# Division of the softmax running-sum additions between the Vector and GpSimd engines, and the waits of the GpSimd additions

A Trainium2 kernel in raw Bass, reviewed for correctness before it was run.

## The reference

~~~python
import numpy as np
import jax
import jax.numpy as jnp
def _softmax(x, axis=-1):
    return jax.nn.softmax(x, axis=axis)
def _gelu(x):
    return jax.nn.gelu(x, approximate=True)
def _silu(x):
    return jax.nn.silu(x)
def _sigmoid(x):
    return jax.nn.sigmoid(x)
def _layernorm(x, axis=-1, eps=1e-05):
    m = jnp.mean(x, axis=axis, keepdims=True)
    v = jnp.var(x, axis=axis, keepdims=True)
    return (x - m) / jnp.sqrt(v + eps)
def _scatter_add(tgt, idx, src, axis=0):
    return tgt.at[idx].add(src)
def _segment_sum(src, seg, n):
    return jax.ops.segment_sum(src, seg, n)
kernel_name = 'mk_adaln_d1_jaxref_r8_47fcbb'
def setup_inputs(seed: int=0):
    np.random.seed(seed)
    _w = jnp.asarray
    def _L0_attn_setup():
        import math
        import jax, jax.numpy as jnp
        import numpy as np
        H = 32
        NOPE = 64
        ROPE = 64
        VD = 128
        QHD = NOPE + ROPE
        KVR = 32
        EPS = 1e-06
        def _yarn_cos_sin(seq_len, dim=ROPE, base=10000.0, factor=128.0, beta_fast=32.0, beta_slow=1.0, orig_max=1024, mscale=1.0, mscale_all_dim=1.0):
            def corr_dim(r):
                return dim * math.log(orig_max / (r * 2 * math.pi)) / (2 * math.log(base))
            low = max(math.floor(corr_dim(beta_fast)), 0)
            high = min(math.ceil(corr_dim(beta_slow)), dim - 1)
            hi = high + 0.001 if low == high else float(high)
            ramp = np.clip((np.arange(dim // 2, dtype=np.float32) - low) / (hi - low), 0.0, 1.0)
            inv_freq_mask = 1.0 - ramp
            freq_extra = 1.0 / base ** (np.arange(0, dim, 2, dtype=np.float32) / dim)
            freq_inter = freq_extra / factor
            inv_freq = freq_inter * (1.0 - inv_freq_mask) + freq_extra * inv_freq_mask
            t = np.arange(seq_len, dtype=np.float32)
            freqs = np.outer(t, inv_freq)
            emb = np.concatenate([freqs, freqs], axis=-1)
            def gm(s, m):
                return 1.0 if s <= 1 else 0.1 * m * math.log(s) + 1.0
            ms = gm(factor, mscale) / gm(factor, mscale_all_dim)
            return (jnp.asarray(np.cos(emb) * ms), jnp.asarray(np.sin(emb) * ms))
        def _rmsnorm(x, w, eps=EPS):
            var = jnp.mean(jnp.square(x), axis=-1, keepdims=True)
            return x * jax.lax.rsqrt(var + eps) * w
        def _deinterleave(x):
            d = x.shape[-1]
            x = x.reshape(*x.shape[:-1], d // 2, 2)
            return jnp.concatenate([x[..., 0], x[..., 1]], axis=-1)
        def _rotate_half(x):
            d = x.shape[-1] // 2
            return jnp.concatenate([-x[..., d:], x[..., :d]], axis=-1)
        def _apply_rope(x, cos, sin):
            return x * cos + _rotate_half(x) * sin
        key = jax.random.key(seed)
        ks = jax.random.split(key, 6)
        B, S, D = (1, 256, 512)
        std = 0.02
        return {'x': jax.random.normal(ks[0], (B, S, D), dtype=jnp.float32), 'wq_a': jax.random.normal(ks[1], (128, D), dtype=jnp.float32) * std, 'q_a_ln_w': jnp.ones((128,), dtype=jnp.float32), 'wq_b': jax.random.normal(ks[2], (H * QHD, 128), dtype=jnp.float32) * std, 'wkv_a': jax.random.normal(ks[3], (KVR + ROPE, D), dtype=jnp.float32) * std, 'kv_a_ln_w': jnp.ones((KVR,), dtype=jnp.float32), 'wkv_b': jax.random.normal(ks[4], (H * (NOPE + VD), KVR), dtype=jnp.float32) * std, 'wo': jax.random.normal(ks[5], (D, H * VD), dtype=jnp.float32) * std}
    _L0_attn_in = _L0_attn_setup()
    def _L0_ffn_setup():
        import jax, jax.numpy as jnp
        import numpy as np
        B, S, D, I = (4, 256, 512, 1376)
        def _dequant_matmul(x, w_int8, scale):
            w = w_int8.astype(x.dtype)
            return jnp.einsum('bsd,od->bso', x, w) * scale
        key = jax.random.key(seed)
        ks = jax.random.split(key, 7)
        x = jax.random.normal(ks[0], (B, S, D), dtype=jnp.float32)
        gate_w = jax.random.randint(ks[1], (I, D), -127, 128, dtype=jnp.int32)
        up_w = jax.random.randint(ks[2], (I, D), -127, 128, dtype=jnp.int32)
        down_w = jax.random.randint(ks[3], (D, I), -127, 128, dtype=jnp.int32)
        gate_s = jax.random.uniform(ks[4], (1,), dtype=jnp.float32) * 0.01 + 0.001
        up_s = jax.random.uniform(ks[5], (1,), dtype=jnp.float32) * 0.01 + 0.001
        down_s = jax.random.uniform(ks[6], (1,), dtype=jnp.float32) * 0.01 + 0.001
        return {'x': x, 'gate_w': gate_w, 'gate_s': gate_s, 'up_w': up_w, 'up_s': up_s, 'down_w': down_w, 'down_s': down_s}
    _L0_ffn_in = _L0_ffn_setup()
    _L0_c = _w((lambda *s: np.random.randn(*s).astype(np.float32) * 0.05)(1, 512))
    _L0_wmod = _w((lambda *s: np.random.randn(*s).astype(np.float32) * 0.05)(512, 6 * 512) * 512 ** (-0.5))
    _d = {'L0_attn_x': _L0_attn_in['x'], 'L0_attn_wq_a': _L0_attn_in['wq_a'], 'L0_attn_q_a_ln_w': _L0_attn_in['q_a_ln_w'], 'L0_attn_wq_b': _L0_attn_in['wq_b'], 'L0_attn_wkv_a': _L0_attn_in['wkv_a'], 'L0_attn_kv_a_ln_w': _L0_attn_in['kv_a_ln_w'], 'L0_attn_wkv_b': _L0_attn_in['wkv_b'], 'L0_attn_wo': _L0_attn_in['wo'], 'L0_ffn_gate_w': _L0_ffn_in['gate_w'], 'L0_ffn_gate_s': _L0_ffn_in['gate_s'], 'L0_ffn_up_w': _L0_ffn_in['up_w'], 'L0_ffn_up_s': _L0_ffn_in['up_s'], 'L0_ffn_down_w': _L0_ffn_in['down_w'], 'L0_ffn_down_s': _L0_ffn_in['down_s'], 'L0_c': _L0_c, 'L0_wmod': _L0_wmod}
    _x0 = _d['L0_attn_x']
    _d['L0_attn_x'] = jax.random.normal(jax.random.fold_in(jax.random.key(seed), 1), (1, 1024, 512), dtype=_x0.dtype)
    del _x0
    return _d
def reference(L0_attn_x, L0_attn_wq_a, L0_attn_q_a_ln_w, L0_attn_wq_b, L0_attn_wkv_a, L0_attn_kv_a_ln_w, L0_attn_wkv_b, L0_attn_wo, L0_ffn_gate_w, L0_ffn_gate_s, L0_ffn_up_w, L0_ffn_up_s, L0_ffn_down_w, L0_ffn_down_s, L0_c, L0_wmod):
    def _L0_attn_ref(x, wq_a, q_a_ln_w, wq_b, wkv_a, kv_a_ln_w, wkv_b, wo):
        import math
        import jax, jax.numpy as jnp
        import numpy as np
        H = 32
        NOPE = 64
        ROPE = 64
        VD = 128
        QHD = NOPE + ROPE
        KVR = 32
        EPS = 1e-06
        def _yarn_cos_sin(seq_len, dim=ROPE, base=10000.0, factor=128.0, beta_fast=32.0, beta_slow=1.0, orig_max=1024, mscale=1.0, mscale_all_dim=1.0):
            def corr_dim(r):
                return dim * math.log(orig_max / (r * 2 * math.pi)) / (2 * math.log(base))
            low = max(math.floor(corr_dim(beta_fast)), 0)
            high = min(math.ceil(corr_dim(beta_slow)), dim - 1)
            hi = high + 0.001 if low == high else float(high)
            ramp = np.clip((np.arange(dim // 2, dtype=np.float32) - low) / (hi - low), 0.0, 1.0)
            inv_freq_mask = 1.0 - ramp
            freq_extra = 1.0 / base ** (np.arange(0, dim, 2, dtype=np.float32) / dim)
            freq_inter = freq_extra / factor
            inv_freq = freq_inter * (1.0 - inv_freq_mask) + freq_extra * inv_freq_mask
            t = np.arange(seq_len, dtype=np.float32)
            freqs = np.outer(t, inv_freq)
            emb = np.concatenate([freqs, freqs], axis=-1)
            def gm(s, m):
                return 1.0 if s <= 1 else 0.1 * m * math.log(s) + 1.0
            ms = gm(factor, mscale) / gm(factor, mscale_all_dim)
            return (jnp.asarray(np.cos(emb) * ms), jnp.asarray(np.sin(emb) * ms))
        def _rmsnorm(x, w, eps=EPS):
            var = jnp.mean(jnp.square(x), axis=-1, keepdims=True)
            return x * jax.lax.rsqrt(var + eps) * w
        def _deinterleave(x):
            d = x.shape[-1]
            x = x.reshape(*x.shape[:-1], d // 2, 2)
            return jnp.concatenate([x[..., 0], x[..., 1]], axis=-1)
        def _rotate_half(x):
            d = x.shape[-1] // 2
            return jnp.concatenate([-x[..., d:], x[..., :d]], axis=-1)
        def _apply_rope(x, cos, sin):
            return x * cos + _rotate_half(x) * sin
        B, S, D = x.shape
        m = 0.1 * 1.0 * math.log(128.0) + 1.0
        softmax_scale = QHD ** (-0.5) * m * m
        q = _rmsnorm(x @ wq_a.T, q_a_ln_w) @ wq_b.T
        q = q.reshape(B, S, H, QHD)
        q_nope, q_pe = (q[..., :NOPE], q[..., NOPE:])
        ckv_kpe = x @ wkv_a.T
        ckv, k_pe = (ckv_kpe[..., :KVR], ckv_kpe[..., KVR:])
        kv = _rmsnorm(ckv, kv_a_ln_w) @ wkv_b.T
        kv = kv.reshape(B, S, H, NOPE + VD)
        k_nope, v = (kv[..., :NOPE], kv[..., NOPE:])
        cos, sin = _yarn_cos_sin(S)
        q_pe = _apply_rope(_deinterleave(q_pe), cos[None, :, None, :], sin[None, :, None, :])
        k_pe = _apply_rope(_deinterleave(k_pe), cos[None, :, :], sin[None, :, :])
        q_full = jnp.concatenate([q_nope, q_pe], axis=-1)
        k_full = jnp.concatenate([k_nope, jnp.broadcast_to(k_pe[:, :, None, :], (B, S, H, ROPE))], axis=-1)
        scores = jnp.einsum('bqhd,bkhd->bhqk', q_full, k_full) * softmax_scale
        causal = jnp.tril(jnp.ones((S, S), dtype=bool))
        scores = jnp.where(causal[None, None], scores, jnp.finfo(scores.dtype).min)
        attn = jax.nn.softmax(scores, axis=-1)
        out = jnp.einsum('bhqk,bkhd->bqhd', attn, v).reshape(B, S, H * VD)
        return out @ wo.T
    def _L0_ffn_ref(x, gate_w, gate_s, up_w, up_s, down_w, down_s):
        import jax, jax.numpy as jnp
        import numpy as np
        B, S, D, I = (4, 256, 512, 1376)
        def _dequant_matmul(x, w_int8, scale):
            w = w_int8.astype(x.dtype)
            return jnp.einsum('bsd,od->bso', x, w) * scale
        gate = jax.nn.silu(_dequant_matmul(x, gate_w, gate_s))
        up = _dequant_matmul(x, up_w, up_s)
        out = _dequant_matmul(gate * up, down_w, down_s)
        return out.astype(x.dtype)
    x = L0_attn_x
    mod = (_silu(L0_c) @ L0_wmod).reshape(L0_c.shape[0], 6, 1, -1)
    sa, ca, ga, sb, cb, gb = (mod[:, 0], mod[:, 1], mod[:, 2], mod[:, 3], mod[:, 4], mod[:, 5])
    ga = (2 * (ga >= 0) - 1) * jnp.maximum(jnp.abs(ga), 0.25)
    gb = (2 * (gb >= 0) - 1) * jnp.maximum(jnp.abs(gb), 0.25)
    h = _layernorm(x, axis=-1) * (1 + ca) + sa
    x = x + ga * _L0_attn_ref(h, L0_attn_wq_a, L0_attn_q_a_ln_w, L0_attn_wq_b, L0_attn_wkv_a, L0_attn_kv_a_ln_w, L0_attn_wkv_b, L0_attn_wo)
    h = _layernorm(x, axis=-1) * (1 + cb) + sb
    x = x + gb * _L0_ffn_ref(h, L0_ffn_gate_w, L0_ffn_gate_s, L0_ffn_up_w, L0_ffn_up_s, L0_ffn_down_w, L0_ffn_down_s)
    return x
_drawn_inputs = setup_inputs
def setup_inputs(seed=0):
    import zlib
    import numpy as np
    out = dict(_drawn_inputs(seed))
    spreads = {'L0_attn_q_a_ln_w': (1.0, 0.6), 'L0_attn_kv_a_ln_w': (1.0, 0.6)}
    factors = {'L0_attn_wq_a': 8.0,
     'L0_attn_wq_b': 8.0,
     'L0_attn_wkv_a': 8.0,
     'L0_attn_wkv_b': 8.0,
     'L0_attn_wo': 8.0}
    for name, (base, spread) in spreads.items():
        noise = np.random.default_rng([zlib.crc32(name.encode()), seed]).standard_normal(out[name].shape)
        drawn = base * np.exp(spread * noise) if base else spread * noise
        out[name] = jnp.asarray(drawn.astype(out[name].dtype))
    for name, factor in factors.items():
        out[name] = (out[name] * factor).astype(out[name].dtype)
    return out
~~~

## The kernel before

This version passed the check below.

Parts that the change does not touch are left out, as marked.

~~~python
import concourse.bass as bass
from concourse import mybir
from concourse.alu_op_type import AluOpType as ALU
from contextlib import ExitStack
import math
import numpy as np
F32 = mybir.dt.float32
F32R = mybir.dt.float32r
BF16 = mybir.dt.bfloat16
I32 = mybir.dt.int32
ACT = mybir.ActivationFunctionType
AX = mybir.AxisListType
P = 128
S, D, H = 1024, 512, 32
R, L, HALF = 128, 32, 32
NOPE, VD = 64, 128
I = 1376
G, HG = 8, 4
KR = 2 * HALF + L
MASK_ROWS = P - KR - 1
KD = D // P
NS = S // P
QB = 512
NQB = S // QB
NC, IT = I // P, I % P
NCH = NC + 1
EPS_RMS, EPS_LN = 1e-6, 1e-5
FLOOR = 0.25
MASKED = -1e30
STEPS = [(qb, kt) for qb in range(NQB) for kt in range((qb + 1) * QB // P)]
NSTEP = len(STEPS)
ADDS = [s for s in range(NSTEP) if STEPS[s][1] > 0]
NADD = len(ADDS)
ROWS = R + KR + 2 * HALF
KV = R + 2 * HALF
COLUMN_PARTS, ROW_PARTS = [1, 0, 4, 3], [2, 5]
PARTS = [(qt, kt) for qt in range(NS) for kt in range(qt + 1)]
HANDED = (1,)
def is_diagonal(k):
    return PARTS[k][0] == PARTS[k][1]
def mask_levels():
    sizes = [4] * (MASK_ROWS - 3) + [5] * 3
    starts = [sum(sizes[:n]) for n in range(len(sizes))]
    assert sum(sizes) == P - 1
    return list(zip(starts, sizes))
def mask_rows():
    k = np.zeros((2, L, P), np.float32)
    q = np.zeros((2, L, P), np.float32)
    for n, (start, size) in enumerate(mask_levels()):
        hide, keep, near = (20, 32, 4) if size == 4 else (16, 23, 0)
        row, at = 1 + n, 0
        for i in range(size):
            if i > 0:
                at += hide + (keep if i % 2 == 0 else near)
            q[0, row, start + i] = -2.0 ** (hide - at)
            if i % 2 == 0:
                q[1, row, start + i] = -2.0 ** (hide - at)
            else:
                k[0, row, start + 1 + i:] = 2.0 ** at
            k[1, row, start + 1 + i:] = 2.0 ** at
    k[1, 0] = 1.0
    return np.concatenate([k, q]).transpose(1, 0, 2)
def softmax_scale():
    m = 0.1 * math.log(128.0) + 1.0
    return (NOPE + 2 * HALF) ** -0.5 * m * m
def width(s):
    qb, kt = STEPS[s]
    return min(QB, (qb + 1) * QB - kt * P)
def add_is_narrow(s):
    return width(s) <= 2 * P
def units_of(s):
    return width(s) // P
def first_tile(s):
    return (STEPS[s][0] + 1) * QB // P - units_of(s)
ORDER = sorted(range(NSTEP), key=lambda s: (STEPS[s][0], min(s, max(n for n in range(NSTEP) if STEPS[n][0] == STEPS[s][0]) - 1),
                                            units_of(s)))
EXPS = [(s, i, min(2, units_of(s) - i)) for s in ORDER for i in range(0, units_of(s), 2)]
NEXP = len(EXPS)
FIRST_EXP = [min(e for e in range(NEXP) if EXPS[e][0] == s) for s in range(NSTEP)]
LAST_EXP = [max(e for e in range(NEXP) if EXPS[e][0] == s) for s in range(NSTEP)]
DIAGONALS = [s for s in range(NSTEP) if first_tile(s) == STEPS[s][1]]
UNITS = [(s, i) for s in ORDER for i in range(units_of(s))]
NUNIT = len(UNITS)
LATE_VALUES = LATE_SUMS = (NSTEP - 2, NSTEP - 1)
WIDE_ADDS = [s for s in ADDS if not add_is_narrow(s)]
NARROW_ADDS = [s for s in ADDS if add_is_narrow(s)]
SHARED = [(s, s + 1) if units_of(s) == 2 else (s,) for s in ADDS if units_of(s) > 1]
SLOTS = 3
def slot_uses():
    uses, last, turn = {}, {}, 0
    for w in range(G):
        for n, steps in enumerate(SHARED):
            slot = turn % SLOTS if w < G - 1 else n % 2
            turn += 1
            column = 0
            for s in steps:
                uses[w, s] = (slot, column, last.get(slot))
                column += width(s)
            last[slot] = (w, steps[-1])
    return uses
USES = slot_uses()
def blocks_of(qb):
    return (qb + 1) * QB // P
class Signals:
    def __init__(self, sem):
        self.c, self.crow, self.small, self.rope, self.tables, self.wa = (
            sem("c_loaded"), sem("c_rows_loaded"), sem("small_loaded"), sem("rope_loaded"), sem("tables_loaded"), sem("wa_loaded"))
        self.x = [sem(f"x_tile{st}") for st in range(NS)]
        self.wm = [sem(f"wmod{n}_loaded") for n in range(6)]
        self.w, self.xr, self.wv = sem("weights_loaded"), sem("x_reloaded"), sem("wv_loaded")
        self.wo = [sem("wo_even_loaded"), sem("wo_odd_loaded")]
        self.const, self.one, self.silu, self.silur, self.scb = (
            sem("constants"), sem("bias_row"), sem("silu_c"), sem("silu_rows"), sem("scb"))
        self.lnq, self.bias = sem("lnq_scaled"), sem("projection_bias")
        self.m, self.mc, self.tw = sem("bias_products"), sem("mod_columns"), sem("shift_twice")
        self.mv, self.sq, self.rs, self.xn = sem("moments"), sem("roots"), sem("rstd"), sem("x_normal")
        self.wah, self.wal = sem("wa_high"), sem("wa_low")
        self.tr, self.hi, self.lo = sem("h_turned"), sem("h_high"), sem("h_low")
        self.pj, self.ss, self.rt, self.inv = sem("projected"), sem("squares"), sem("rms_roots"), sem("rms_inverse")
        self.rk, self.vr = sem("key_products"), sem("values_kept")
        self.cr, self.kr, self.t2 = sem("latents_read"), sem("key_made"), sem("latents_turned")
        self.qh, self.ql = sem("latents_high"), sem("latents_low")
        self.wf, self.wh, self.wl = sem("w_folded"), sem("w_high"), sem("w_low")
        self.side, self.free = sem("side_filled"), [sem(f"bank{b}_free") for b in RINGS[1]]
        self.rp = sem("rotary_products")
        self.re, self.th, self.lh, self.tl = sem("rotated"), sem("rot_high"), sem("latent_high"), sem("rot_low")
        self.q = [[sem(f"q_half{hf}_sent{h}") for h in range(HG)] for hf in range(2)]
        self.qr = [sem("first_rests0_sent"), sem("first_rests1_sent")]
        self.nm, self.nd = sem("maxima_joined"), sem("maxima_sent")
        self.gp, self.gcp = sem("gate_products"), sem("gates_copied")
        self.mask = sem("more_constants")
        self.mr, self.mm, self.mk, self.mq = (
            sem("mask_rows_loaded"), sem("mask_rows_made"), sem("mask_rows_even_sent"),
            [sem("mask_rows_odd_high_sent"), sem("mask_rows_odd_low_sent")])
        self.sc, self.p, self.pv = sem("scores"), sem("weights"), sem("values")
        self.ad = sem("added")
        self.o, self.rd, self.no = sem("values_copied"), sem("sums_inverted"), sem("values_normal")
        self.mh, self.gt = sem("fold_high"), sem("gate_floor")
        self.ah, self.al, self.y, self.yr, self.yg = (
            sem("attn_high"), sem("attn_low"), sem("products"), sem("products_gated"), sem("residual"))
        self.mv2, self.sq2, self.rs2, self.xn2 = sem("moments2"), sem("roots2"), sem("rstd2"), sem("x_normal2")
        self.tr2, self.full2, self.hi2, self.lo2 = sem("h2_turned"), sem("h2_full"), sem("h2_high"), sem("h2_low")
        self.fw = [sem("gates_even_loaded"), sem("gates_odd_loaded")]
        self.fd = [sem("down_even_loaded"), sem("down_odd_loaded")]
        self.fh, self.fl, self.fdh, self.fdl = sem("ffn_high"), sem("ffn_low"), sem("down_high"), sem("down_low")
        self.fg, self.fu, self.fsg, self.fhid = sem("gate"), sem("up"), sem("silu_gate"), sem("hidden")
        self.hh, self.hl = sem("hidden_high"), sem("hidden_low")
        self.y2, self.yr2, self.ot = sem("down"), sem("down_gated"), sem("out_tile")
        self.oh = sem("out_half")
        self.st = [sem("stored_even"), sem("stored_odd")]
class Memory:
    def __init__(self, nc):
        self.nc = nc
        self.at = 16512
        take = self.take
        self.ident = take("ident", [P, P])
        self.ones = take("ones", [P, L])
        self.gate_a = take("gate_a", [P, D])
        self.gate_b = take("gate_b", [P, D])
        self.lnq = take("lnq", [P, 1])
        self.cT = take("cT", [P, KD])
        self.silu_c = take("silu_c", [P, KD])
        self.ffn_s = take("ffn_s", [P, 3])
        self.mod_col = take("mod_col", [P, 4, KD])
        self.eps = take("eps", [P, 2])
        self.stats = take("stats", [P, NS, 6])
        self.shift = take("shift", [P, NS])
        self.mv = take("mv", [P, NS, 2])
        self.rstd = take("rstd", [P, NS])
        queries = self.at
        self.Q = take("Q", [P, 2, 2, NQB, HG, QB], F32R)
        self.TQ = take("TQ", [P, 3, 2, S], F32R)
        wide = self.at
        self.wide = take("wide", [P, NC, S])
        rest = self.at
        self.KH = take("KH", [P, S], F32R)
        self.KL = take("KL", [P, S], F32R)
        self.V = take("V", [P, NS, L])
        late = self.at
        self.QNH = take("QNH", [P, S], F32R)
        self.QNL = take("QNL", [P, S], F32R)
        self.sin = take("sin", [P, S])
        self.cos = take("cos", [P, S])
        big = self.at
        self.PR = take("PR", [P, 3, HG, QB])
        self.RD = take("RD", [P, QB])
        self.inverse = take("inverse", [P, QB // L])
        rotated = self.at
        self.RT = take("RT", [P, 4, 512])
        self.MX = take("MX", [P, NS, 2, HG, NS // 2, P // L])
        loaded = self.at
        self.WP = take("WP", [P, 2 * P])
        self.WN = take("WN", [P, HG // 2, R])
        self.WK = take("WK", [P, HG // 2, 2 * L])
        self.WF = take("WF", [P, 3 * P])
        self.WH = take("WH", [P, 3 * P], F32R)
        self.WL = take("WL", [P, 3 * P], F32R)
        self.at = max(self.at, loaded + 4 * 4 * D)
        folded_end = self.at
        self.NM = take("NM", [P, L], F32R)
        self.identb = take("identb", [P, P], BF16)
        self.c_rows = take("c_rows", [P, D])
        self.NMj = take("NMj", [P, 2, HG, NS // 2, P // L])
        self.at = wide
        self.WA = take("WA", [P, KD, ROWS])
        self.WAH = take("WAH", [P, KD, ROWS], F32R)
        self.WAL = take("WAL", [P, KD, ROWS], F32R)
        self.bias = take("bias", [P, ROWS], F32R)
        self.oner = take("oner", [P, P], F32R)
        self.twice = take("twice", [P, KD, P])
        self.rope_k = take("rope_k", [P, NS, 2, 2 * HALF])
        self.lnkv = take("lnkv", [P, L])
        self.squares = take("squares", [P, 2, R + L])
        self.ms = take("ms", [P, 2, 2])
        self.rms = take("rms", [P, 2, 2])
        self.qn = take("qn", [P, 2, R])
        self.rot = take("rot", [P, 2, 2, 2 * HALF])
        self.key = take("key", [P, 2, KR])
        low_early = take("low_early", [P, NS // 2, KD, P], F32R)
        self.mask_raw = take("mask_raw", [P, 2 * 2, P])
# ... lines 221 to 291 left out
    def slot(self, w, s):
        qb, kt = STEPS[s]
        if kt == 0:
            return self.SUM[qb]
        slot, column, _ = USES[w, s]
# ... lines 297 to 300 left out
        else:
            whole = self.TQ[:, 0].bitcast(F32).rearrange("p l (n q) -> p (l n) q", q=QB)
        return whole[:, :, column:column + width(s)]
    def out_of(self, g, qb):
        return self.attn[:, g, qb * QB:(qb + 1) * QB]
STAGE = [
# ... lines 307 to 311 left out
LAST = [
# ... lines 313 to 351 left out
TABLES = [stage_table(w) for w in range(G)]
FIRST_FOLDS = [("w", 0)]
FIRST_QUERIES = [[(kind, 0, hf) for kind in ("even", "odd", "lat", "low", "split")] for hf in range(2)]
FIRST_QUERIES[1].remove(("low", 0, 1))
FIRST_QUERIES[1].insert(3, ("w", 1))
MOD_STEPS = [("modstep", 0, n, k) for n in range(2) for k in range(KD)]
INPUT_STEPS = {2: FIRST_FOLDS, NS - 3: FIRST_QUERIES[0][0:2], NS - 2: FIRST_QUERIES[0][2:5],
               NS - 1: [("rest", 0, 0)] + MOD_STEPS[0:1], NS: MOD_STEPS[1:2]}
FIRST_MAXIMA = MOD_STEPS[2:3]
MOD_PIECES = dict(zip((6, 12, 17, 21, 25), ([step] for step in MOD_STEPS[3:])))
MOD_PIECES.update({8: [("modrow", 0, 0)], 30: [("modrow", 0, 1)]})
LOW_PIECES = {0: [("low", 0, 1)], 14: [("low", 1, 0)], len(PARTS) - 1: [("lat", 1, 1)]}
HANDED_PIECES = {3: [("even", 1, 0)], 7: [("odd", 1, 0)], 11: [("lat", 1, 0), ("sum", 1, 0)], 14: [("split", 1, 0)],
# ... lines 365 to 371 left out
BANKED = ("w", "even", "odd", "lat", "part", "rows", "den", "fold")
RINGS = ((5, 6, 7), (3, 4, 5, 6, 7))
FIRST_BANK = 3
# ... lines 375 to 381 left out
TURN = side_turns()
# ... lines 383 to 392 left out
BANKS = side_banks()
# ... lines 394 to 403 left out
def sp_program(nc, t, out, M, S_):
# ... lines 405 to 518 left out
    for m in range(2, G):
        load_wo(m)
        if m == G - 1:
            third = max((w, s) for w, s in USES if USES[w, s][0] == 2)
            sp.wait_ge(S_.pv, NSTEP * third[0] + third[1] + 1)
            sp.wait_ge(S_.ad, NADD * third[0] + ADDS.index(third[1]) + 1)
            sp.dma_start(M.x1, t["x"].rearrange("(n p) d -> p n d", p=P)).then_inc(S_.xr, 16)
    sp.wait_ge(S_.mc, 2 + 2 * KD)
# ... lines 527 to 544 left out
def pe_program(nc, M, PS, S_):
# ... lines 546 to 620 left out
    def maxima_part(g, k):
        qt, kt = PARTS[k]
        f, rows = qt // 4, P if is_diagonal(k) else KR
        bank = side_bank(TURN[("part", g, k)])
        if kt == 0 and qt % 4 == 0:
            for h in range(HG):
                pe.wait_ge(S_.q[f][h], 16 * (g + 1))
        if k == 0 and g == 0:
            pe.wait_ge(S_.mk, 64)
        if k == 0 and g == 1:
            pe.wait_ge(S_.mq[0], 16)
        pe.matmul(bank, M.KH[0:rows, kt * P:(kt + 1) * P], M.Q[0:rows, g % 2, 0, f, :, qt % 4 * P:(qt % 4 + 1) * P],
                  start=True, stop=True).then_inc(S_.side, 1)
    def maxima_rows(g):
# ... lines 635 to 637 left out
    def denominator(w, qb):
        bank = side_bank((DEN0, DEN1)[qb][w])
        pe.wait_ge(S_.ad, NADD * w + (3 if qb == 0 else NADD))
        for h in range(HG):
            ins = pe.matmul(bank[h * L:(h + 1) * L, :], M.ones[:], M.SUM[qb][:, h, :], start=True, stop=True)
# ... lines 643 to 669 left out
    def scores(w, s, i):
        qb, kt = STEPS[s]
        e = FIRST_EXP[s] + i // 2
        turn = NEXP * w + e
        if i % 2 == 0 and turn >= 2:
            pe.wait_ge(S_.p, turn - 1)
        ks = slice(kt * P, (kt + 1) * P)
        q0 = (first_tile(s) + i) * P - qb * QB
        qs = slice(q0, q0 + P)
# ... lines 679 to 695 left out
    def values(w, s):
        qb, kt = STEPS[s]
        wd = width(s)
        pe.wait_ge(S_.p, NEXP * w + LAST_EXP[s] + 1)
        if kt == 0 and 2 * w + qb > 0:
            pe.wait_ge(S_.o, 2 * w + qb)
        for h in range(HG):
            ins = pe.matmul(PS[h * L:(h + 1) * L, 4, QB - wd:QB], M.V[:, kt, :], M.slot(w, s)[:, h, :],
                            start=(kt == 0), stop=(kt == blocks_of(qb) - 1))
        ins.then_inc(S_.pv, 1)
    pe.wait_ge(S_.const, 5)
    turn_inputs(0)
# ... lines 708 to 835 left out
def act_program(nc, t, M, PS, S_):
# ... lines 837 to 939 left out
    def exponentials(w, e):
        s, i, n = EXPS[e]
        qb, kt = STEPS[s]
        turn = NEXP * w + e
        act.wait_ge(S_.sc, turn + 1)
        if i == 0 and kt == 0:
            if w > 0:
                act.wait_ge(S_.side, (DEN0, DEN1)[qb][w - 1] + 1)
        elif i == 0 and USES[w, s][2] is not None:
            before, step = USES[w, s][2]
            act.wait_ge(S_.pv, NSTEP * before + step + 1)
            act.wait_ge(S_.ad, NADD * before + ADDS.index(step) + 1)
        if kt > 0 and i == 0 and w == G - 2 and USES[w, s][0] == 2:
            for hf in range(2):
                for h in range(HG):
# ... lines 955 to 958 left out
    def empty(w, qb):
        act.wait_ge(S_.pv, NSTEP * w + (4 if qb == 0 else NSTEP))
        if w == G - 2 and qb == 0:
            act.wait_ge(S_.ad, NADD * w)
        act.activation(M.out_of(w, qb), PS[:, 4, :], ACT.Copy).then_inc(S_.o, 1)
    root(0)
# ... lines 965 to 988 left out
    for w in range(G):
        for n, (s, i) in enumerate(UNITS):
# ... lines 991 to 993 left out
            for name in TABLES[w][n]:
                if name[0] == "values":
                    for before in name[2]:
                        if before in (3, NSTEP - 1):
                            empty(name[1], STEPS[before][0])
                else:
# ... lines 1000 to 1014 left out
    def chunk_high(ch):
# ... lines 1016 to 1019 left out
        act.activation(M.FH[b][:, :, :, 0:m], M.WI[:, b, :, :, 0:m], ACT.Copy).then_inc(S_.fh, 1)
    act.wait_ge(S_.pv, NSTEP * G)
    act.wait_ge(S_.ad, NADD * G)
    act.activation(M.rstd[:, 2:3], M.eps[:, 1:2], ACT.Sqrt)
    for st in range(NS - 1):
# ... lines 1025 to 1074 left out
def dve_program(nc, M, PS, S_):
# ... lines 1076 to 1171 left out
    def part_reduced(g, k):
        qt, kt = PARTS[k]
        turn = TURN[("part", g, k)]
        if k == 0 and g == 0:
            dve.wait_ge(S_.mask, 2)
        dve.wait_ge(S_.side, turn + 1)
        dve.tensor_reduce(M.MX[:, kt, qt // 4, :, qt % 4, :],
                          PS[:, bank_of(turn), :].rearrange("p (h s q) -> p h s q", h=HG, q=L), axis=AX.X, op=ALU.max,
                          apply_transpose=True).then_inc(S_.free[bank_of(turn) - FIRST_BANK], 1)
# ... lines 1181 to 1252 left out
    def add(w, s):
        qb, kt = STEPS[s]
        wd = width(s)
        j = ADDS.index(s)
        dve.wait_ge(S_.p, NEXP * w + LAST_EXP[s] + 1)
        if kt == 1:
            dve.wait_ge(S_.pv, NSTEP * w + s)
        if NADD * w + j > 0:
            dve.wait_ge(S_.ad, NADD * w + j)
        sums = M.SUM[qb][:, :, QB - wd:QB]
        dve.tensor_tensor(sums, sums, M.slot(w, s), ALU.add).then_inc(S_.ad, 1)
    dve.wait_ge(S_.const, 5)
    dve.wait_ge(S_.silu, 1)
# ... lines 1266 to 1333 left out
        dve.reciprocal(M.rstd[:, b:b + 1], M.rstd[:, b:b + 1]).then_inc(S_.rs2, 1)
        dve.wait_ge(S_.rs2, st + 1)
        if st >= 2:
            dve.wait_ge(S_.tr2, st - 1)
        dve.tensor_scalar(M.xn2[:, b, :], M.x1[:, st, :], M.mv[:, b, 0:1], M.rstd[:, b:b + 1],
                          ALU.subtract, ALU.mult).then_inc(S_.xn2, 1)
    def h2_high(st):
        dve.wait_ge(S_.full2, st + 1)
        dve.tensor_copy(M.h2H[:, :, st * P:(st + 1) * P], M.full2[:, st % 2]).then_inc(S_.hi2, 1)
    def chunk_low(ch):
        b, m = ch % 2, P if ch < NC else IT
        dve.wait_ge(S_.fh, ch + 1)
        dve.tensor_tensor(M.FL[b][:, :, :, 0:m], M.WI[:, b, :, :, 0:m], M.FH[b][:, :, :, 0:m].bitcast(F32),
                          ALU.subtract).then_inc(S_.fl, 1)
    attn_low(0)
    attn_low(1)
    sums_copied(G - 1, 1)
    invert(G - 1, 1)
    for st in range(NS - 1):
        gated(st)
        if st + 2 < NS:
            attn_low(st + 2)
        if st == 0:
            for d in range(KD):
                mod_late(3, d)
        if st >= 2:
            h2_high(st - 2)
        normalise2(st)
        if st == NS // 2:
            chunk_low(0)
    gated(NS - 1)
    chunk_low(1)
    h2_high(NS - 3)
    normalise2(NS - 1)
    h2_high(NS - 2)
    h2_high(NS - 1)
    def down_low(ch):
        m = P if ch < NC else IT
        dve.wait_ge(S_.fdh, ch + 1)
        dve.tensor_tensor(M.DL[0:m, ch, :], M.DI[0:m, ch % 2, :], M.DH[0:m, ch, :].bitcast(F32),
                          ALU.subtract).then_inc(S_.fdl, 1)
    def hidden(ch):
        b, m = ch % 2, P if ch < NC else IT
        dve.wait_ge(S_.fsg, ch + 1)
        dve.wait_ge(S_.fu, ch + 1)
        dve.scalar_tensor_tensor(
            out=M.wide[:, ch, :] if ch < NC else M.hid_rest[0:m, :],
            in0=PS[0:m, 4 * b + 2:4 * b + 4, :].rearrange("p b n -> p (b n)"), scalar=M.ffn_s[0:m, 1:2],
            in1=M.SG[0:m, :], op0=ALU.mult, op1=ALU.mult).then_inc(S_.fhid, 1)
    def hidden_low(st, rest):
        b = st % 2
        dve.wait_ge(S_.hh, 2 * st + 1 + rest)
        if not rest:
            dve.tensor_tensor(M.HL[b][:, 0:NC, :], M.wide[:, :, st * P:(st + 1) * P], M.HH[b][:, 0:NC, :].bitcast(F32),
                              ALU.subtract).then_inc(S_.hl, 1)
        else:
            dve.tensor_tensor(M.HL[b][0:IT, NC, :], M.hid_rest[0:IT, st * P:(st + 1) * P],
                              M.HH[b][0:IT, NC, :].bitcast(F32), ALU.subtract).then_inc(S_.hl, 1)
    def gated2(st):
        b = st % 2
        dve.wait_ge(S_.y2, st + 1)
        if st >= 2:
            dve.wait_ge(S_.ot, st - 1)
        for cols in (slice(0, D),) if st < NS - 1 else (slice(0, D // 2), slice(D // 2, D)):
            dve.scalar_tensor_tensor(out=M.Y2[:, b, cols], in0=PS[:, 4 + b, cols], scalar=M.ffn_s[:, 2:3],
                                     in1=M.gate_b[:, cols], op0=ALU.mult, op1=ALU.mult).then_inc(S_.yr2, 1)
    hidden(0)
    down_low(0)
    for ch in range(2, NCH):
        chunk_low(ch)
        down_low(ch - 1)
        hidden(ch - 1)
    down_low(NC)
    hidden_low(0, 0)
    hidden(NC)
    hidden_low(0, 1)
    for st in range(NS):
        if st < NS - 1:
            hidden_low(st + 1, 0)
            hidden_low(st + 1, 1)
        gated2(st)
    dve.wait_ge(S_.st[1], 16 * (NS // 2 - 1))
    for half in range(2):
        cols = slice(half * D // 2, (half + 1) * D // 2)
        dve.wait_ge(S_.yr2, NS + half)
        dve.tensor_tensor(M.OT[:, 1, cols], M.x1[:, NS - 1, cols], M.Y2[:, 1, cols], ALU.add).then_inc(S_.oh, 1)
def pool_program(nc, M, S_):
    pool = nc.gpsimd
    pool.memset(M.ident[:], 0.0).then_inc(S_.const, 1)
    pool.memset(M.ones[:], 1.0).then_inc(S_.const, 1)
    pool.memset(M.eps[:, 0:1], EPS_RMS).then_inc(S_.const, 1)
    pool.memset(M.eps[:, 1:2], EPS_LN).then_inc(S_.const, 1)
    pool.wait_ge(S_.const, 4)
    pool.affine_select(out=M.ident[:], in_=M.ident[:], compare_op=ALU.not_equal, fill=1.0,
                       base=0, pattern=[[-1, P]], channel_multiplier=1).then_inc(S_.const, 1)
    pool.wait_ge(S_.const, 5)
    pool.memset(M.oner[:].bitcast(F32), 1.0).then_inc(S_.one, 1)
    pool.wait_ge(S_.one, 1)
    pool.memset(M.twice[:], 0.0).then_inc(S_.one, 1)
    pool.wait_ge(S_.one, 2)
    pool.memset(M.identb[:], 0.0).then_inc(S_.mask, 1)
    pool.memset(M.MX[:], MASKED).then_inc(S_.mask, 1)
    pool.wait_ge(S_.mask, 1)
    pool.affine_select(out=M.identb[:], in_=M.identb[:], compare_op=ALU.not_equal, fill=1.0, base=0,
                       pattern=[[-1, P]], channel_multiplier=1).then_inc(S_.mask, 1)
    pool.wait_ge(S_.mask, 3)
    pool.wait_ge(S_.mr, 16)
    pool.tensor_copy(M.mask_made[KR:P], M.mask_raw[KR:P]).then_inc(S_.mm, 1)
    pool.wait_ge(S_.mm, 1)
    def keys(st):
        b = st % 2
        rot = M.rot[:, b].rearrange("p r (c n) -> p r c n", c=2)
        pool.wait_ge(S_.rk, st + 1)
        if st >= 2:
            pool.wait_ge(S_.t2, st - 1)
        pool.tensor_tensor(M.key_parts(b)[:, 0:2], rot[:, 0], rot[:, 1], ALU.add).then_inc(S_.kr, 1)
        pool.wait_ge(S_.cr, st + 1)
        pool.tensor_copy(M.V[:, st, :], M.key_parts(b)[:, 2]).then_inc(S_.vr, 1)
    def weights_low(g):
        pool.wait_ge(S_.wh, g + 1)
        pool.tensor_tensor(M.WL[:], M.WF[:], M.WH[:].bitcast(F32), ALU.subtract).then_inc(S_.wl, 1)
    def rotate(g, hf):
        for kind in ("even", "odd"):
            pool.wait_ge(S_.free[bank_of(TURN[(kind, g, hf)]) - FIRST_BANK], freed((kind, g, hf)))
        rt = M.RT2 if (g, hf) == (0, 1) else M.RT
        pool.tensor_tensor(rt[:, 0, :], rt[:, 0, :], rt[:, 1, :], ALU.subtract).then_inc(S_.re, 1)
        pool.tensor_tensor(rt[:, 3, :], rt[:, 2, :], rt[:, 3, :], ALU.add).then_inc(S_.re, 1)
    def rotate_even(g, hf):
        cols = slice(hf * 512, hf * 512 + 512)
        half = 2 * (g - 1) + hf
        pool.wait_ge(S_.free[bank_of(TURN[("even", g, hf)]) - FIRST_BANK], freed(("even", g, hf)))
        pool.tensor_tensor(M.RT[:, 3, :], M.RT[:, 0, :], M.sin[:, cols], ALU.mult).then_inc(S_.rp, 1)
        pool.wait_ge(S_.rp, 4 * half + 1)
        pool.tensor_tensor(M.RT[:, 0, :], M.RT[:, 0, :], M.cos[:, cols], ALU.mult).then_inc(S_.rp, 1)
    def rotate_odd(g, hf):
        cols = slice(hf * 512, hf * 512 + 512)
        half = 2 * (g - 1) + hf
        pool.wait_ge(S_.free[bank_of(TURN[("odd", g, hf)]) - FIRST_BANK], freed(("odd", g, hf)))
        pool.tensor_tensor(M.RT[:, 2, :], M.RT[:, 1, :], M.cos[:, cols], ALU.mult).then_inc(S_.rp, 1)
        pool.wait_ge(S_.rp, 4 * half + 3)
        pool.tensor_tensor(M.RT[:, 1, :], M.RT[:, 1, :], M.sin[:, cols], ALU.mult).then_inc(S_.rp, 1)
    def rotated_sum(g, hf):
        pool.wait_ge(S_.rp, 4 * (2 * (g - 1) + hf) + 4)
        pool.tensor_tensor(M.RT[:, 0, :], M.RT[:, 0, :], M.RT[:, 1, :], ALU.subtract).then_inc(S_.re, 1)
        pool.tensor_tensor(M.RT[:, 3, :], M.RT[:, 2, :], M.RT[:, 3, :], ALU.add).then_inc(S_.re, 1)
    def narrow_add(w, s):
        qb, kt = STEPS[s]
        wd = width(s)
        j = ADDS.index(s)
        pool.wait_ge(S_.p, NEXP * w + LAST_EXP[s] + 1)
        pool.wait_ge(S_.ad, NADD * w + j)
        sums = M.SUM[qb][:, :, QB - wd:QB]
        pool.tensor_tensor(sums, sums, M.slot(w, s), ALU.add).then_inc(S_.ad, 1)
    def split_low(g, hf):
        cols = slice(hf * 512, hf * 512 + 512)
        if (g, hf) != (0, 1):
            pool.wait_ge(S_.free[bank_of(TURN[("lat", g, hf)]) - FIRST_BANK], freed(("lat", g, hf)))
        pool.wait_ge(S_.th, 2 * g + hf + 1)
        pool.tensor_tensor(M.TQ[:, 0:2, 1, cols], M.RE2 if (g, hf) == (0, 1) else M.RE, M.TQ[:, 0:2, 0, cols].bitcast(F32),
                           ALU.subtract).then_inc(S_.tl, 1)
    def normalise(w, qb):
        pool.wait_ge(S_.o, 2 * w + qb + 1)
        pool.wait_ge(S_.rd, 2 * (2 * w + qb + 1))
        pool.tensor_tensor(M.out_of(w, qb), M.out_of(w, qb), M.RD[:], ALU.mult).then_inc(S_.no, 1)
    def side(key):
        kind, g = key[0:2]
        if kind == "w":
            weights_low(g)
        elif kind == "even" and g in HANDED:
            rotate_even(g, key[2])
        elif kind == "odd" and g in HANDED:
            rotate_odd(g, key[2])
        elif kind == "sum":
            rotated_sum(g, key[2])
        elif kind == "odd" and (g, key[2]) != (0, 0):
            rotate(g, key[2])
        elif kind == "rest" or kind == "split" and (g, key[2]) != (0, 0):
            split_low(g, key[2])
        elif kind == "norm":
            normalise(g, key[2])
    for st in range(NS + 1):
        if st < NS:
            keys(st)
        if st == NS - 3:
            pool.wait_ge(S_.tables, 32)
        for key in INPUT_STEPS.get(st, ()):
            side(key)
    for key in FIRST_QUERIES[1] + FIRST_MAXIMA:
        side(key)
    for w in range(G):
        for n in range(NUNIT):
            for name in TABLES[w][n]:
                if name[0] == "add" and name[2] in NARROW_ADDS:
                    narrow_add(name[1], name[2])
                else:
                    side(name)
    for s in LATE_SUMS:
        if s in NARROW_ADDS:
            narrow_add(G - 1, s)
    normalise(G - 1, 1)
    def residual(st):
        pool.wait_ge(S_.yr, st + 1)
        pool.tensor_tensor(M.x1[:, st, :], M.x1[:, st, :], M.Y[:, st % 2], ALU.add).then_inc(S_.yg, 1)
    def h2_low(st):
        pool.wait_ge(S_.hi2, st + 1)
        cols = slice(st * P, (st + 1) * P)
        pool.tensor_tensor(M.h2L[:, :, cols], M.full2[:, st % 2], M.h2H[:, :, cols].bitcast(F32),
                           ALU.subtract).then_inc(S_.lo2, 1)
    pool.wait_ge(S_.xr, 16)
    for st in range(NS):
        residual(st)
        if st >= 2:
            h2_low(st - 2)
    h2_low(NS - 2)
    h2_low(NS - 1)
    for st in range(NS - 1):
        b = st % 2
        pool.wait_ge(S_.yr2, st + 1)
        if st >= 2:
            pool.wait_ge(S_.st[b], 16 * (st // 2))
        pool.tensor_tensor(M.OT[:, b], M.x1[:, st, :], M.Y2[:, b], ALU.add).then_inc(S_.ot, 1)
def build(nc, t, out):
    with ExitStack() as top:
        S_ = Signals(lambda name: top.enter_context(nc.semaphore(name)))
        PS = top.enter_context(nc.psum_tensor("PS", [P, 8, 512], F32))
        M = Memory(nc)
        sp_program(nc, t, out, M, S_)
        act_program(nc, t, M, PS, S_)
        pool_program(nc, M, S_)
        dve_program(nc, M, PS, S_)
        pe_program(nc, M, PS, S_)
        nc.all_engine_barrier()
def rotary_tables():
    dim, base, factor, orig = 2 * HALF, 10000.0, 128.0, 1024
    def corr(r):
        return dim * math.log(orig / (r * 2 * math.pi)) / (2 * math.log(base))
    low, high = max(math.floor(corr(32.0)), 0), min(math.ceil(corr(1.0)), dim - 1)
    hi = high + 0.001 if low == high else float(high)
    ramp = np.clip((np.arange(dim // 2, dtype=np.float32) - low) / (hi - low), 0.0, 1.0)
    keep = 1.0 - ramp
    extra = 1.0 / base ** (np.arange(0, dim, 2, dtype=np.float32) / dim)
    inv = extra / factor * (1.0 - keep) + extra * keep
    freqs = np.outer(np.arange(S, dtype=np.float32), inv)
    return np.cos(freqs).astype(np.float32), np.sin(freqs).astype(np.float32)
def kernel(**inputs):
    import concourse.bacc as bacc
    from concourse.bass_utils import run_bass_kernel_spmd
    a = {k: np.asarray(v) for k, v in inputs.items()}
    cosT, sinT = (m.T for m in rotary_tables())
    wq = a["L0_attn_wq_b"].reshape(G, HG, NOPE + 2 * HALF, R)
    pe_rows = wq[:, :, NOPE:, :].reshape(G, HG, HALF, 2, R)
    wkv = a["L0_attn_wkv_b"].reshape(G, HG, NOPE + VD, L)
    ckv, kpe = a["L0_attn_wkv_a"][:L], a["L0_attn_wkv_a"][L:]
    wa = np.concatenate([a["L0_attn_wq_a"], kpe[0::2], kpe[1::2], ckv, kpe[1::2], kpe[0::2]], 0)
    pairs = lambda w: w[:, :, :NOPE, :].reshape(G, HG // 2, 2, NOPE, -1).transpose(0, 2, 3, 1, 4)
    wk = np.zeros((G, 2, NOPE, HG // 2, 2, L), np.float32)
    for n in range(2):
        wk[:, n, :, :, n, :] = pairs(wkv)[:, n]
    chunks = lambda w: w.T.reshape(KD, P, -1).transpose(1, 0, 2)
    t = {
        "x": a["L0_attn_x"][0],
        "c": a["L0_c"].reshape(KD, P).T,
        "c_rows": np.tile(a["L0_c"], (P, 1)),
        "wmod_c": a["L0_wmod"].reshape(D, 6, KD, P).transpose(1, 3, 2, 0)[COLUMN_PARTS],
        "wmod_r": a["L0_wmod"].reshape(KD, P, 6, D).transpose(2, 1, 0, 3)[ROW_PARTS],
        "wa": chunks(wa),
        "lnq": a["L0_attn_q_a_ln_w"].reshape(R, 1),
        "lnkv": np.tile(a["L0_attn_kv_a_ln_w"], (P, 1)),
        "ffn_s": np.tile(np.concatenate([a["L0_ffn_gate_s"], a["L0_ffn_up_s"], a["L0_ffn_down_s"]]), (P, 1)),
        "cos": np.tile(cosT, (4, 1)),
        "sin": np.tile(sinT, (4, 1)),
        "rope_k": np.stack([np.concatenate([cosT, cosT]).T, np.concatenate([-sinT, sinT]).T], 1)
                  .reshape(NS, P, 2, 2 * HALF).transpose(1, 0, 2, 3),
        "wq_pe": pe_rows.transpose(0, 4, 3, 1, 2).reshape(G, R, 2 * P),
        "wq_nope": pairs(wq).reshape(G, P, HG // 2 * R),
        "wk": wk.reshape(G, P, HG * L),
        "wv": wkv[:, :, NOPE:, :].transpose(2, 0, 1, 3).reshape(VD, G * HG * L),
        "wo": a["L0_attn_wo"].reshape(D, G, HG, VD).transpose(1, 3, 2, 0).reshape(G, VD, HG * D),
        "mask_rows": mask_rows(),
        "gate_w": chunks(a["L0_ffn_gate_w"]),
        "up_w": chunks(a["L0_ffn_up_w"]),
        "down_w": a["L0_ffn_down_w"].T,
    }
    nc = bacc.Bacc("TRN2", target_bir_lowering=False, num_devices=1)
    arrays, aps = {}, {}
    for name, v in t.items():
        v = np.ascontiguousarray(v)
        arrays["in_" + name] = v
        aps[name] = nc.dram_tensor("in_" + name, v.shape, mybir.dt.from_np(v.dtype), kind="ExternalInput").ap()
    out = nc.dram_tensor("out_0", (S, D), F32, kind="ExternalOutput").ap()
    build(nc, aps, out)
    r = run_bass_kernel_spmd(nc, [arrays], core_ids=[0])
    return r.results[0]["out_0"].reshape(1, S, D)
~~~

## The change

The softmax denominators are built by adding each key block's exponentials into `M.SUM[qb]`. The Vector engine does this for wide blocks and GpSimd for narrow ones. The change raises the limit in `add_is_narrow` to three tiles, so the 384-column blocks move to GpSimd and the Vector engine has less to do in each group. `narrow_add` takes over the waits that the Vector version has for a first addition: the values matmul that still reads the sums, and no wait on the add count for the very first one.

~~~diff
--- before.py
+++ after.py
@@ -66,9 +66,9 @@
 def width(s):
     qb, kt = STEPS[s]
     return min(QB, (qb + 1) * QB - kt * P)
 def add_is_narrow(s):
-    return width(s) <= 2 * P
+    return width(s) <= 3 * P
 def units_of(s):
     return width(s) // P
 def first_tile(s):
     return (STEPS[s][0] + 1) * QB // P - units_of(s)
@@ -1480,9 +1480,12 @@
         qb, kt = STEPS[s]
         wd = width(s)
         j = ADDS.index(s)
         pool.wait_ge(S_.p, NEXP * w + LAST_EXP[s] + 1)
-        pool.wait_ge(S_.ad, NADD * w + j)
+        if kt == 1:
+            pool.wait_ge(S_.pv, NSTEP * w + s)
+        if NADD * w + j > 0:
+            pool.wait_ge(S_.ad, NADD * w + j)
         sums = M.SUM[qb][:, :, QB - wd:QB]
         pool.tensor_tensor(sums, sums, M.slot(w, s), ALU.add).then_inc(S_.ad, 1)
     def split_low(g, hf):
         cols = slice(hf * 512, hf * 512 + 512)
~~~

## The check

The check is the build for the chip, then a run in the instruction-level simulator with its race detector on. The run must end, and the outputs must be finite and agree with the reference within bounds. The ways it can end:

A. it passes
B. a data race: two accesses to the same memory (SBUF, PSUM or DRAM) that nothing orders, a PSUM bank conflict among them
C. a semaphore race: a wait that different increments can meet, or an increment or clear that is not ordered with a wait and can change what the wait sees
D. deadlock or hang: instructions wait on each other for ever, whether the build finds the cycle, the simulator stops, or the run times out
E. NaN or inf turns up in an output or on the way
F. wrong values: finite, but they differ from the reference by more than the check allows
G. a read of memory that was never written or still holds another tile's data, or an access out of bounds
H. the build refuses the kernel: no space, an operand or instruction that the hardware rules do not allow, or a check of the builder such as low-precision accumulation
I. the chip stops the program with an error

## The review, before the run

**What moves.** `STEPS` has 12 entries. The widths are 512, 384, 256, 128 for `qb` 0, and five times 512, then 384, 256, 128 for `qb` 1. `ADDS` is 1, 2, 3, 5 to 11, so `NADD` is 10. The new limit moves s=1 (`qb` 0, `kt` 1) and s=9 (`qb` 1, `kt` 5). `WIDE_ADDS` becomes 5 to 8 and `NARROW_ADDS` becomes 1, 2, 3, 9, 10, 11. `SHARED`, `USES`, `EXPS` and `UNITS` depend on `units_of`, not on this predicate, so slots and exponential counts stay as they were.

**The `ad` chain.** Each add waits for `NADD * w + j` and adds one, so only one increment can be outstanding, whichever engine runs it. At w=0, s=1 the target is 0 and the wait is skipped, as in the Vector version. At w=1, s=1 the target is 10, met by s=11 of the group before. s=9 waits for 10w+7, which is the Vector engine's s=8. Vector s=5 waits for 10w+3, after GpSimd's 1, 2 and 3. The final count is still 80. No threshold can be met by a different set of increments.

**SUM against the values matmul.** For `kt` 0, `values` reads `M.SUM[qb]` through `M.slot`, and s=1 then overwrites columns 128 to 511. The new `pool.wait_ge(S_.pv, NSTEP * w + s)` asks for 12w+1, which is `values(w, 0)` done. s=9 has `kt` 5 and needs no such wait, because s=5 waited for 12w+5 and the chain carries that order. Without the new lines s=1 would race; with them it is ordered.

**Exponentials.** s=1 waits for `p` at 20w+4, since `LAST_EXP[1]` is 3. The formula is the one used before.

**Reuse of slots and SUM.** `exponentials` waits for `pv` and `ad` of the previous user, by count and not by engine. A new `kt` 0 write into SUM waits for `S_.side` after the denominator matmul, which itself waited for 10w+3 or 10w+10. The reload of `x1` and the ACT program after its group loop also wait on `ad` counts. All of these hold for either engine.

**Operands.** SUM and the slots are SBUF fp32. GpSimd cannot reach PSUM (the Trainium skill, "PSUM — Partial Sum Buffer"), and no PSUM operand is involved. The shape `[P, HG, 384]` has the same rank as the existing narrow adds. Input and output stay on the same partitions, and successive adds have a semaphore wait between them. The arithmetic and its order do not change. s=1 and s=9 never use the TQ-backed slot: in w=6 both sit in slot 0, and slot 2 holds s=5 and s=8.

**Deadlock.** This place deserves the least trust, because `stage_table` is not shown. GpSimd now blocks at s=1 until PE finishes `values(w, 0)`, and at s=9 until Vector finishes s=8. A cycle needs a GpSimd job later in the table on which PE, ACT or Vector depends before those points. It could also come from a table that lists add 2 before add 1, or add 10 before add 9. PE, ACT, Vector and GpSimd walk the same `TABLES[w][n]` in order. Steps 10 and 11 are the late sums, which fits 9 coming before them. With rotations, splits and normalisations consumed after their own table place, moving an add between engines closes no cycle.

**Order the Vector engine loses.** It no longer waits for `p` and `ad` at s=1 and s=9, nor for `pv` at s=1, so hidden Vector code could have leaned on those waits. However, `part_reduced` waits for `S_.side` at every part. PE's `scores` waits for `p` at `turn - 1`, and the denominators wait for `ad`. Most of the same knowledge therefore reaches Vector through PE. After the loop, `ad` at 80 and `pv` at 96 gate the next phase on ACT.

**Dispatch.** GpSimd tests `NARROW_ADDS`. The Vector side must use the complementary list, otherwise an add would run twice or not at all. `WIDE_ADDS` is derived from the same predicate, and no shown line uses it, so it presumably serves that purpose.

Chances: A 80%, B 6%, C 2%, D 8%, E 0.5%, F 2%, G 0.5%, H 0.5%, I 0.5%.

Forecast: A

## The result

The version passed the check.

## An earlier try

An earlier version of this change failed with a data race:

~~~text
RaceCondition: Single-core race (core 0)
READ(wide_65) without proper synchronization with prior op WRITE(wide_65) which is Pool instruction #56, but this READ is only synchronized with Pool instructions through #53.
Prior Instruction I-1649 :  PL TensorTensor wait:S[added]>=0 out=[dt.float32@wide_65_set+8320:[[10240, 128], [512, 4], [1, 384]]] in=[dt.float32@wide_65_set+8320:[[10240, 128], [512, 4], [1, 384]], dt.float32@PR_73_set:[[6144, 128], [512, 4], [1, 384]]] op=AluOpType.add  update:S[added]++1
Current Instruction I-4074 :  PE Matmult wait:S[weights]>=2 out=[dt.float32@PS_set+2048:[[4096, 32], [1, 512]]] in=[dt.float32@wide_65_set+8192:[[10240, 128], [1, 512]], dt.float32@V_68_set:[[256, 128], [1, 32]]] start_tensor_calc=True stop_tensor_calc=False tile_size=(128, 32) tile_position=(0, 0) 
~~~

From that version to this one:

~~~diff
--- before.py
+++ after.py
@@ -1475,19 +1475,22 @@
     def rotated_sum(g, hf):
         pool.wait_ge(S_.rp, 4 * (2 * (g - 1) + hf) + 4)
         pool.tensor_tensor(M.RT[:, 0, :], M.RT[:, 0, :], M.RT[:, 1, :], ALU.subtract).then_inc(S_.re, 1)
         pool.tensor_tensor(M.RT[:, 3, :], M.RT[:, 2, :], M.RT[:, 3, :], ALU.add).then_inc(S_.re, 1)
     def narrow_add(w, s):
         qb, kt = STEPS[s]
         wd = width(s)
         j = ADDS.index(s)
         pool.wait_ge(S_.p, NEXP * w + LAST_EXP[s] + 1)
-        pool.wait_ge(S_.ad, NADD * w + j)
+        if kt == 1:
+            pool.wait_ge(S_.pv, NSTEP * w + s)
+        if NADD * w + j > 0:
+            pool.wait_ge(S_.ad, NADD * w + j)
         sums = M.SUM[qb][:, :, QB - wd:QB]
         pool.tensor_tensor(sums, sums, M.slot(w, s), ALU.add).then_inc(S_.ad, 1)
     def split_low(g, hf):
         cols = slice(hf * 512, hf * 512 + 512)
         if (g, hf) != (0, 1):
             pool.wait_ge(S_.free[bank_of(TURN[("lat", g, hf)]) - FIRST_BANK], freed(("lat", g, hf)))
         pool.wait_ge(S_.th, 2 * g + hf + 1)
         pool.tensor_tensor(M.TQ[:, 0:2, 1, cols], M.RE2 if (g, hf) == (0, 1) else M.RE, M.TQ[:, 0:2, 0, cols].bitcast(F32),
                            ALU.subtract).then_inc(S_.tl, 1)
~~~

## Which parts matter

Each of these was run through the same check:

- the change without its part at lines 70 to 70 (from `return width(s) <= 2 * P`) of the kernel before: passed the check
- the change without its part at lines 1484 to 1484 (from `pool.wait_ge(S_.ad, NADD * w + j)`) of the kernel before: failed with a data race ("RaceCondition: Single-core race (core 0) / READ(wide_65) without proper synchronization with prior op WRITE(wide_65) which is Pool instruction #56, but this READ is only synchronized with Pool instructions through #53. / Prior Instruction I-1649 :  PL TensorTensor wait:S[added]>=0 out=[dt.float32@wide_65_set+8320:[[10240, 128], [512, 4], [1, 384]]] in=[dt.float32@wide_65_set+8320:[[10240, 128], [512, 4], [1, 384]], dt.float32@PR_73_set:[[6144, 128], [512, 4], [1, 384]]] op=AluOpType.add  update:S[added]++1")

## Why

**The first addition against the values matmul.** This is the place that decided the outcome. `slot` returns `M.SUM[qb]` when `kt` is 0, so `values(w, 0)` reads the sums themselves. The addition s=1 then overwrites columns 128 to 511 of the same rows.

Before the change only the Vector engine ran a first addition, and its `add` has `if kt == 1: dve.wait_ge(S_.pv, NSTEP * w + s)`. `narrow_add` had no such wait. It served only s=2, 3, 10 and 11, whose `kt` is 2, 3, 6 and 7.

With `width(s) <= 3 * P` the two 384-column additions move to GpSimd: s=1 (`kt` 1) and s=9 (`kt` 5). The new `pool.wait_ge(S_.pv, NSTEP * w + s)` restores the order for s=1.

**What the runs decide.** The earlier try moved the additions without the new waits and failed. The prior write is a Pool addition of 384 columns from offset 8320, with `wait:S[added]>=0`, so it is s=1 of w=0. The read is a PE matmul of 512 columns from offset 8192 with `S[weights]>=2`, the first matmul of `values(0, 0)`.

GpSimd's wait on `p` (4 for this addition) says that the exponentials are finished, not that PE has read them. The change without its part at line 1484 failed with the same report. The change without its part at line 70 passed: no addition with `kt` 1 is narrow then, so the new wait is never emitted.

**The count means the right matmul.** For w=0 the target is 1. For later groups it is 12w+1, and `values(w, 0)` first waits for `S_.o` at 2w. The increment that brings `o` there comes from `empty(w - 1, 1)`, which waits for `pv` at 12w. All earlier values matmuls are therefore counted before `values(w, 0)` starts.

**s=9 needs no values wait.** It waits for `ad` at 10w+7, reached when the Vector engine has finished s=8. That chain starts in `qb` 1 with s=5, which is still a Vector addition and waits for `pv` at 12w+5. The order of the read in `values(w, 4)` is carried along the `ad` chain.

**The `ad` chain across engines.** Each addition waits for exactly the number of additions before it and adds one, so at most one is in flight. GpSimd runs 1, 2, 3, Vector 5 to 8, GpSimd 9, 10, 11: ten per group and 80 in all. `denominator` waits by count, for 10w+3 or 10w+10, and so does the reuse of a slot in `exponentials`. Neither depends on which engine counted.

**One predicate.** `WIDE_ADDS` and `NARROW_ADDS` both follow `add_is_narrow`, so each addition is in exactly one list. A limit changed for one engine only would run an addition twice or never, and the `ad` counts would no longer fit (not run).

**What is not settled.** The new `pv` wait and the guard `if NADD * w + j > 0` were dropped together, never apart. The race concerns a read that only the `pv` wait orders. The earlier try reached the simulator with `S[added]>=0`, so the guard is not shown to be needed. The table that places GpSimd's work is not printed; that it closes no cycle rests on the run having ended.

## On a chip

The pass leaves speed open: the Trainium skill, in "GPSIMD Engine Reference", measures a two-input fp32 add on GpSimd at nearly twice the Vector engine's time for 2048 elements, and the moved additions have 1536 per partition. Whether the move saves time on a chip is shown by no run above.

## The review in hindsight

The deciding step was right: "Without the new lines s=1 would race; with them it is ordered." The earlier try and the run without the new waits confirm the first half, and the pass agrees with the second. The account of s=9, ordered through s=5 and the `ad` chain, also agrees with the pass.

The step "12w+1, which is `values(w, 0)` done" was stated without saying why a late values matmul of the group before could not supply that count. The printed lines close it: `pe.wait_ge(S_.o, 2 * w + qb)` in `values` and the `pv` wait in `empty`.

One step rests on a branch of `slot` that is not printed: "s=1 and s=9 never use the TQ-backed slot" is worked out for w=6 only, and by `slot_uses` s=1 also sits in slot 2 at w=1 (turn 8). The printed lines agree with the step: `exponentials` has its extra wait for slot 2 at `w == G - 2` alone. The forecast did not rest on it.

## What to carry to other kernels

When work moves from one engine to another, compare the waits of the two versions of the routine line by line: the receiving routine may lack a wait because its old cases never needed it. For an update in place, list every reader of the old contents. A wait that the producer has finished does not order the update after another engine's read; the update needs an order after that reader's own completion, by a direct wait or, as for s=9, through a chain of waits that starts with one. Then check which increment can be the one that meets the count.
